# A change to a kernel

A Trainium2 kernel in Tile. Each change is traced through the code before it is run; then its result is given, and at the end why.

## The kernel

This version passes the check below.

~~~python
from contextlib import ExitStack
import numpy as np
import concourse.bass as bass
import concourse.tile as tile
from concourse import mybir
from concourse._compat import with_exitstack
F32 = mybir.dt.float32
AF = mybir.ActivationFunctionType
ALU = mybir.AluOpType
PSUM = bass.MemoryType.PSUM
DRAM = bass.MemoryType.DRAM
P = 128
C = 64
W = 128
HH = W // 2
N = 512
SEQ = N // W
NCH = W // SEQ
NS = 16
NQ = 4
NG = 4
NTAP = 4
EPS = 1e-5
LAG = 4
@with_exitstack
def tile_mamba2d_then_resblock(ctx: ExitStack, tc: tile.TileContext, x, par, gn, p_w, o_w, new_p, bn, cst, out):
    nc = tc.nc
    B = x.shape[0]
    FREE = HH * W
    NT = FREE // N
    const = ctx.enter_context(tc.tile_pool(name="const", bufs=1))
    dram = ctx.enter_context(tc.tile_pool(name="dram", bufs=1, space=DRAM))
    x1_d = dram.tile([B, P, FREE], F32, name="x1_d")
    c1_d = dram.tile([B, P, FREE], F32, name="c1_d")
    c2_d = dram.tile([B, P, FREE], F32, name="c2_d")
    w2_d = dram.tile([P, 9, P], F32, name="w2_d")
    def load(shape, src, name):
        t = const.tile(shape, F32, name=name)
        nc.sync.dma_start(out=t, in_=src)
        return t
    gmat = load([P, P], cst["gmat"], "gmat")
    gnw = load([P, 1], gn[0], "gnw")
    gnb = load([P, 1], gn[1], "gnb")
    bnp = [load([P, 1], v, f"bn{i}") for i, v in enumerate(bn)]
    w1 = const.tile([P, 9, P], F32, name="w1")
    st1 = const.tile([P, B, NT, 6], F32, name="st1")
    fold = const.tile([P, 32], F32, name="fold")
    wt = []
    with tc.tile_pool(name="prep", bufs=2) as prep, tc.tile_pool(name="prep_ps", bufs=2, space=PSUM) as prep_ps:
        ident = prep.tile([P, P], F32, name="ident", bufs=1)
        nc.sync.dma_start(out=ident, in_=cst["ident"])
        iv = ident.rearrange("p (c n) -> p n c", n=4)
        nc.vector.tensor_add(fold, iv[:, 0, :], iv[:, 1, :])
        nc.vector.tensor_add(fold, fold, iv[:, 2, :])
        nc.vector.tensor_add(fold, fold, iv[:, 3, :])
        for o, p in enumerate(par):
            inw = prep.tile([P, 2 * P], F32, name="inw")
            for hf in range(2):
                nc.sync.dma_start(out=inw[hf * C : (hf + 1) * C, :], in_=p["in_wT"])
            cw = prep.tile([P, NTAP, P], F32, name="cw")
            nc.scalar.dma_start(out=cw, in_=p["conv_wT"].partition_broadcast(P))
            wc = const.tile([P, 2, NTAP, P], F32, name=f"wc{o}")
            wz = const.tile([P, 2, P], F32, name=f"wz{o}")
            nc.vector.memset(wc, 0.0)
            nc.vector.memset(wz, 0.0)
            for hf in range(2):
                h = slice(hf * C, (hf + 1) * C)
                for j in range(NTAP):
                    nc.vector.tensor_mul(wc[h, hf, j, :], inw[h, 0:P], cw[h, j, :])
                nc.vector.tensor_copy(wz[h, hf, :], inw[h, P : 2 * P])
            xpr = prep.tile([4, P], F32, name="xpr")
            nc.sync.dma_start(out=xpr, in_=p["xp_w"][0:4, :])
            dtw = prep.tile([4, P], F32, name="dtw")
            nc.sync.dma_start(out=dtw, in_=p["dt_wT"])
            wd_ps = prep_ps.tile([P, P], F32, name="wd_ps")
            nc.tensor.matmul(wd_ps, xpr, dtw, start=True, stop=True)
            wd = const.tile([P, P], F32, name=f"wd{o}")
            nc.vector.tensor_copy(wd, wd_ps)
            xpT = const.tile([P, 4 + 2 * NS], F32, name=f"xpT{o}")
            nc.scalar.dma_start(out=xpT, in_=p["xp_wT"])
            wb = const.tile([P, NG, 32, 4], F32, name=f"wb{o}")
            for g in range(NG):
                nc.vector.tensor_copy(
                    wb[:, g], xpT[:, 4 + 4 * g : 8 + 4 * g].unsqueeze(1).to_broadcast([P, 32, 4])
                )
            A = const.tile([P, NQ, NG], F32, name=f"A{o}")
            av = p["A_log"].rearrange("(q c) (g n) -> q g c n", c=32, n=4)
            with nc.allow_non_contiguous_dma(reason="a few hundred elements, once"):
                for q in range(NQ):
                    for g in range(NG):
                        nc.scalar.dma_start(out=A[:, q, g : g + 1], in_=av[q, g].unsqueeze(2))
            nc.scalar.activation(A, A, AF.Exp)
            nc.vector.tensor_scalar(A, A, -1.0, None, ALU.mult)
            owT = prep.tile([P, C], F32, name="owT")
            nc.scalar.dma_start(out=owT, in_=p["out_wT"])
            wo = const.tile([P, 2, C], F32, name=f"wo{o}")
            for hf in range(2):
                nc.vector.tensor_scalar(wo[:, hf, :], owT, 0.25, None, ALU.mult)
            wt.append(
                dict(
                    wc=wc, wz=wz, wd=wd, wb=wb.rearrange("p g c n -> p (g c n)"), wbc=xpT[:, 4:], A=A, wo=wo,
                    conv_b=load([P, 1], p["conv_b"], f"conv_b{o}"),
                    dt_b=load([P, 1], p["dt_b"], f"dt_b{o}"),
                    D=load([P, 1], p["D"], f"D{o}"),
                )
            )
        NPAR = p_w.shape[0]
        npb = prep.tile([P, NPAR], F32, name="npb", bufs=1)
        nc.sync.dma_start(out=npb, in_=new_p.partition_broadcast(P))
        osc = prep.tile([P, 1], F32, name="osc", bufs=1)
        nc.vector.memset(osc, 1.0)
        nc.vector.tensor_copy(osc[C:P, :], npb[C:P, NPAR - 1 : NPAR])
        wacc = prep.tile([P, 9, C], F32, name="wacc", bufs=1)
        wflat = wacc.rearrange("p k c -> p (k c)")
        nc.scalar.dma_start(out=wflat, in_=o_w)
        nc.vector.tensor_scalar(wflat, wflat, osc, None, ALU.mult)
        PB = 8
        for i0 in range(0, NPAR, PB):
            pt = prep.tile([P, PB, 9 * C], F32, name="pt")
            nc.sync.dma_start(out=pt, in_=p_w[i0 : i0 + PB].rearrange("i p f -> p i f"))
            for i in range(PB):
                nc.vector.scalar_tensor_tensor(
                    wflat, pt[:, i, :], npb[:, i0 + i : i0 + i + 1], wflat, ALU.mult, ALU.add
                )
        w2s = prep.tile([P, 9, P], F32, name="w2s", bufs=1)
        for k, w in enumerate((w1, w2s)):
            nc.vector.memset(w, 0.0)
            for hf in range(2):
                nc.sync.dma_start(
                    out=w[hf * C : (hf + 1) * C, :, hf * C : (hf + 1) * C], in_=wacc[k * C : (k + 1) * C]
                )
        nc.sync.dma_start(out=w2_d, in_=w2s)
    def pooled(small, ps, mv, mat, tag):
        mean_ps, var_ps = ps
        nc.tensor.matmul(mean_ps, mat, mv[:, 0:1], start=True, stop=True)
        mean = small.tile([P, 1], F32, name=f"m_{tag}", tag="mean")
        nc.vector.tensor_copy(mean, mean_ps)
        dev = small.tile([P, 1], F32, name=f"d_{tag}", tag="dev")
        nc.vector.tensor_sub(dev, mv[:, 0:1], mean)
        v = small.tile([P, 1], F32, name=f"v_{tag}", tag="v")
        nc.vector.scalar_tensor_tensor(v, dev, dev, mv[:, 1:2], ALU.mult, ALU.add)
        nc.tensor.matmul(var_ps, mat, v, start=True, stop=True)
        ve = small.tile([P, 1], F32, name=f"ve_{tag}", tag="ve")
        nc.vector.tensor_scalar(ve, var_ps, EPS, None, ALU.add)
        sq = small.tile([P, 1], F32, name=f"sq_{tag}", tag="sq")
        nc.scalar.activation(sq, ve, AF.Sqrt)
        r = small.tile([P, 1], F32, name=f"r_{tag}", tag="r")
        nc.vector.reciprocal(r, sq)
        t = small.tile([P, 1], F32, name=f"t_{tag}", tag="t")
        nc.vector.tensor_mul(t, r, r)
        nc.vector.tensor_mul(t, t, ve)
        nc.vector.tensor_scalar(t, t, -0.5, 1.5, ALU.mult, ALU.add)
        nc.vector.tensor_mul(r, r, t)
        return mean, r
    def affine(small, mean, r, w, b, tag):
        s = small.tile([P, 1], F32, name=f"s_{tag}", tag="s")
        nc.vector.tensor_mul(s, r, w)
        t = small.tile([P, 1], F32, name=f"b_{tag}", tag="b")
        nc.vector.tensor_mul(t, mean, s)
        nc.vector.tensor_sub(t, b, t)
        return s, t
    with ExitStack() as st:
        big = st.enter_context(tc.tile_pool(name="big", bufs=1))
        rep = st.enter_context(tc.tile_pool(name="rep", bufs=2))
        unit = st.enter_context(tc.tile_pool(name="unit", bufs=8))
        work = st.enter_context(tc.tile_pool(name="work", bufs=2))
        small = st.enter_context(tc.tile_pool(name="small", bufs=2))
        scratch = st.enter_context(tc.tile_pool(name="scratch", bufs=2, space=DRAM))
        psa = st.enter_context(tc.tile_pool(name="psa", bufs=1, space=PSUM))
        psm = st.enter_context(tc.tile_pool(name="psm", bufs=1, space=PSUM))
        xt = big.tile([P, HH, W], F32, name="xt")
        xp = big.tile([P, HH, W], F32, name="xp")
        strips = []
        for k in range(2):
            strip = big.tile([P, SEQ + 2, W + 2], F32, name=f"strip{k}")
            nc.vector.memset(strip, 0.0)
            strips.append(strip)
        dAs = []
        for d in range(2):
            dA = psa.tile([P, 2, SEQ, W], F32, name=f"dA{d}")
            nc.vector.memset(dA, 0.0)
            dAs.append(dA)
        def load_image(b):
            xb = x[b].rearrange("p (h w) -> p h w", w=W)
            RB = HH // 8
            for k in range(8):
                nc.sync.dma_start(out=xt[:, k * RB : (k + 1) * RB, :], in_=xb[:, k * RB : (k + 1) * RB, :])
        def project(ps, lhsT, g, s, start, stop):
            ps = ps.rearrange("p (q t) -> p q t", t=W)
            if g["o"] == 0:
                hf, r = divmod(SEQ * g["i"], HH)
                lo, hi = max(s, 0), W + min(s, 0)
                nc.tensor.matmul(
                    ps[:, :, lo:hi], lhsT[hf], xt[:, r : r + SEQ, lo - s : hi - s], start=start, stop=stop
                )
                return
            for hf in range(2):
                lo, hi = max(hf * HH + s, 0), min((hf + 1) * HH + s, W)
                nc.tensor.matmul(
                    ps[:, :, lo:hi], lhsT[hf], g["xc"][:, :, lo - s - hf * HH : hi - s - hf * HH],
                    start=start and hf == 0, stop=stop and hf == 1, skip_group_check=True,
                )
        def prepare(g, before):
            w = wt[g["o"]]
            if g["o"] == 1:
                g["xc"] = work.tile([P, SEQ, HH], F32, name="xc", bufs=1)
                i = SEQ * g["i"]
                nc.scalar.copy(g["xc"], xt.rearrange("p h w -> p w h")[:, i : i + SEQ, :])
            yield
            cp = psm.tile([P, 2, N], F32, name="cp", tag="pt")
            for d in range(2):
                for s in range(NTAP):
                    j = NTAP - 1 - s
                    project(
                        cp[:, d, :], [w["wc"][:, 0, j, :], w["wc"][:, 1, j, :]], g,
                        s if d == 0 else -s, s == 0, s == NTAP - 1,
                    )
                    if s % 2:
                        yield
            u = work.tile([P, 2, N], F32, name="u")
            nc.scalar.activation(u, cp, AF.Silu, bias=w["conv_b"])
            if before is not None:
                nc.scalar.activation(before["sz"], before["sz"], AF.Silu)
            g["u"] = u
            yield
            dp = psm.tile([P, 2, N], F32, name="dp", tag="pt")
            for d in range(2):
                nc.tensor.matmul(dp[:, d, :], w["wd"], u[:, d, :], start=True, stop=True)
            yield
            zp = psa.tile([P, N], F32, name="zp", tag="b")
            project(zp, [w["wz"][:, 0, :], w["wz"][:, 1, :]], g, 0, True, True)
            g["sz"] = work.tile([P, N], F32, name="sz")
            nc.scalar.copy(g["sz"], zp)
            yield
            nc.scalar.activation(dp, dp, AF.Softplus, bias=w["dt_b"])
            yield
            dd = scratch.tile([2, 2, 32, NQ, N], F32, name="dd")
            def keep(k, v):
                for q in range(NQ):
                    nc.sync.dma_start(
                        out=dd[k, :, :, q, :].rearrange("d c t -> c d t"), in_=v[32 * q : 32 * (q + 1)]
                    )
            du = work.tile([P, 2, N], F32, name="du", tag="nat")
            nc.vector.tensor_mul(du, dp, u)
            keep(1, du)
            yield
            dl = work.tile([P, 2, N], F32, name="dl", tag="nat")
            nc.scalar.copy(dl, dp)
            keep(0, dl)
            yield
            bp = psm.tile([P, 2, N], F32, name="bp", tag="pt")
            for d in range(2):
                nc.tensor.matmul(bp[0 : 2 * NS, d, :], w["wbc"], u[:, d, :], start=True, stop=True)
            yield
            bc = work.tile([2 * NS, 2, N], F32, name="bc", tag="nat")
            nc.scalar.copy(bc, bp[0 : 2 * NS])
            bd = scratch.tile([2 * NS, 2, N], F32, name="bd")
            nc.sync.dma_start(out=bd, in_=bc)
            g.update(dd=dd, bd=bd)
            replicate(g, 0)
            yield
            b_tiles(g)
            yield
        def replicate(g, half):
            for d in range(2):
                for k in range(2):
                    t = rep.tile([P, 2, N], F32, name=f"rep{k}{d}")
                    src = g["dd"][k, d, :, 2 * half : 2 * half + 2, :].rearrange("c q t -> c (q t)")
                    nc.sync.dma_start(
                        out=t.rearrange("p q t -> p (q t)"), in_=src.unsqueeze(1).to_broadcast([32, 4, 2 * N])
                    )
                    g["dl du".split()[k], half, d] = t
        def c_rows(g, ng):
            t = rep.tile([P, 2, N], F32, name="c", bufs=4)
            src = g["bd"][NS + 4 * ng : NS + 4 * ng + 4].rearrange("n d t -> n (d t)")
            nc.sync.dma_start(out=t.rearrange("p d t -> p (d t)"), in_=src.partition_broadcast(32))
            return t
        def b_tiles(g):
            for ng in (0, 2):
                t = rep.tile([P, N], F32, name=f"b{ng}", bufs=1)
                src = g["bd"][4 * ng : 4 * ng + 4, 1, :]
                nc.sync.dma_start(out=t, in_=src.partition_broadcast(32))
                for half in range(2):
                    g["pb", 2 * NG * half + 2 * ng + 1] = t
        def where(r):
            half, k = divmod(r, 2 * NG)
            return half, k // 2, k % 2
        def by_pool(r):
            return r % 4 == 1
        def b_rows(g, r):
            half, ng, d = where(r)
            if by_pool(r):
                return
            pb = psa.tile([P, N], F32, name="pb", tag="b")
            nc.tensor.matmul(pb, wt[g["o"]]["wb"][:, P * ng : P * (ng + 1)], g["u"][:, d, :], start=True, stop=True)
            g["pb", r] = pb
        def decay(g, r):
            half, ng, d = where(r)
            dA = dAs[d]
            t = slice(1, W) if d == 0 else slice(0, W - 1)
            dl = g["dl", half, d].rearrange("p q (s t) -> p q s t", t=W)
            for j in range(2):
                nc.scalar.activation(
                    dA[:, j, :, t], dl[:, j, :, t], AF.Exp, scale=wt[g["o"]]["A"][:, 2 * half + j, ng : ng + 1]
                )
        def drive(g, r, engine):
            half, ng, d = where(r)
            s = unit.tile([P, 2, N], F32, name="s")
            pb = g.pop(("pb", r))
            engine.tensor_mul(s, g["du", half, d], pb.unsqueeze(1).to_broadcast([P, 2, N]))
            g["s", r] = s
        def scan(g, r):
            half, ng, d = where(r)
            a = dAs[d].rearrange("p j s t -> p (j s t)")
            s = g["s", r].rearrange("p j t -> p (j t)")
            if d == 0:
                nc.vector.tensor_tensor_scan(s, a, s, 0.0, ALU.mult, ALU.add)
            else:
                nc.vector.tensor_tensor_scan(s[:, ::-1], a[:, ::-1], s[:, ::-1], 0.0, ALU.mult, ALU.add)
        def weigh(g, r):
            s, c = g["s", r], g.pop(("c", r))
            nc.gpsimd.tensor_mul(s, s, c.unsqueeze(1).to_broadcast([P, 2, N]))
        def add_up(g, r):
            half, ng, d = where(r)
            if r == 0:
                g["yp"] = psa.tile([P, N], F32, name="yp")
            s = g.pop(("s", r))
            for j in range(2):
                q = 2 * half + j
                nc.tensor.matmul(
                    g["yp"][32 * q : 32 * (q + 1), :], fold, s[:, j, :], start=(ng == 0 and d == 0),
                    stop=(ng == NG - 1 and d == 1), skip_group_check=True,
                )
        def skip(g):
            g["y"] = work.tile([P, N], F32, name="y", tag="tok", bufs=3)
            nc.gpsimd.tensor_add(g["y"], g["u"][:, 0, :], g["u"][:, 1, :])
        def gate(g):
            y = g["y"]
            nc.vector.scalar_tensor_tensor(y, y, wt[g["o"]]["D"], g["yp"], ALU.mult, ALU.add)
            nc.gpsimd.tensor_mul(y, y, g["sz"])
        def emit(g):
            o, i, w = g["o"], g["i"], wt[g["o"]]
            op = psm.tile([P, 2, N], F32, name="op", tag="pt")[:, 0, :]
            nc.tensor.matmul(op, w["wo"].rearrange("p h c -> p (h c)"), g["y"], start=True, stop=True)
            yield
            o3 = op.rearrange("p (q t) -> p q t", t=W)
            if o == 0:
                hf, r = divmod(SEQ * i, HH)
                hs = slice(hf * C, (hf + 1) * C)
                nc.scalar.copy(xp[hs, r : r + SEQ, :], o3[hs])
            else:
                for hf in range(2):
                    hs = slice(hf * C, (hf + 1) * C)
                    v = xp[hs, :, SEQ * i : SEQ * (i + 1)].rearrange("p h w -> p w h")
                    nc.vector.tensor_add(v, o3[hs, :, hf * HH : (hf + 1) * HH], v)
                if i == 0:
                    stats[g["b"]] = small.tile([P, NCH, 6], F32, name="gst", bufs=1)
                nc.vector.bn_stats(stats[g["b"]][:, i, :], xp[:, :, SEQ * i : SEQ * (i + 1)])
            yield
        def normalize(b, stt):
            xf = xp.rearrange("p h w -> p (h w)")
            mv = small.tile([P, 2], F32, name="gmv")
            nc.vector.bn_aggr(mv, stt)
            ps = psm.tile([P, 2, N], F32, name="gps", tag="pt")
            mean, r = pooled(small, [ps[:, j, 0:1] for j in range(2)], mv, gmat, "gn")
            s, t = affine(small, mean, r, gnw, gnb, "gn")
            yield
            V = 2 * N
            for k in range(FREE // V):
                v = xf[:, V * k : V * (k + 1)]
                nc.scalar.activation(v, v, AF.Silu, bias=t, scale=s)
                if k % 2 == 0:
                    continue
                for j in range(4 * (k // 2), 4 * (k // 2) + 4):
                    xr = work.tile([P, N], F32, name="xr", tag="tok", bufs=3)
                    c = slice(N * j, N * (j + 1))
                    nc.sync.dma_start(out=xr, in_=x[b][:, c])
                    nc.gpsimd.tensor_add(xr, xr, xf[:, c])
                    nc.sync.dma_start(out=x1_d[b][:, c], in_=xr)
                    if j % 2:
                        yield
        def strip_of(b, t):
            x1 = x1_d[b].rearrange("p (h w) -> p h w", w=W)
            strip = strips[t % 2]
            lo, hi = max(SEQ * t - 1, 0), min(SEQ * (t + 1) + 1, HH)
            nc.sync.dma_start(out=strip[:, lo - SEQ * t + 1 : hi - SEQ * t + 1, 1 : W + 1], in_=x1[:, lo:hi, :])
            if t == 0:
                nc.vector.memset(strip[0:C, 0, :], 0.0)
                nc.sync.dma_start(out=strip[C:P, 0, 1 : W + 1], in_=x1[0:C, HH - 1, :])
            if t == NT - 1:
                nc.vector.memset(strip[C:P, SEQ + 1, :], 0.0)
                nc.sync.dma_start(out=strip[0:C, SEQ + 1, 1 : W + 1], in_=x1[C:P, 0, :])
        def conv1(b):
            for t in range(NT):
                if t == 0:
                    strip_of(b, 0)
                    yield
                if t + 1 < NT:
                    strip_of(b, t + 1)
                ps = psm.tile([P, 2, N], F32, name="cps", tag="pt")[:, 0, :]
                for k in range(9):
                    kh, kw = divmod(k, 3)
                    nc.tensor.matmul(
                        ps.rearrange("p (r w) -> p r w", w=W), w1[:, k, :],
                        strips[t % 2][:, kh : kh + SEQ, kw : kw + W], start=(k == 0), stop=(k == 8),
                    )
                    if k % 3 == 2:
                        yield
                nc.vector.bn_stats(st1[:, b, t, :], ps)
                cs = work.tile([P, N], F32, name="cs", tag="tok", bufs=3)
                nc.scalar.copy(cs, ps)
                nc.sync.dma_start(out=c1_d[b][:, t * N : (t + 1) * N], in_=cs)
                yield
        UN = 4 * NG
        PER = 2 * NCH
        PREP = (0, 1, 2, 3, 4, 5, 6, 7, 8, 9, 10, 11, 12, 13)
        OUT = 13
        CONV = (14, 15, 0, 1)
        gs = [dict(b=b, o=o, i=i) for b in range(B) for o in range(2) for i in range(NCH)]
        total = UN * len(gs)
        stats = {}
        pieces, norm, conv3, output = (iter(()) for _ in range(4))
        def at(s):
            return gs[s // UN], s % UN
        def fetch(s):
            if s < total and s % 2 == 0:
                g, r = at(s)
                t = c_rows(g, where(r)[1])
                for d in range(2):
                    g["c", r + d] = t[:, d, :]
        with tc.manual_schedule():
            load_image(0)
            for _ in prepare(gs[0], None):
                pass
            fetch(0)
            fetch(2)
            decay(*at(0))
            b_rows(*at(0))
            drive(*at(0), nc.vector)
            drive(*at(1), nc.gpsimd)
            for s in range(total + UN):
                n, r = divmod(s, UN)
                live = n < len(gs)
                prev = gs[n - 1] if n else None
                if r == 0:
                    for _ in pieces:
                        pass
                    pieces = prepare(gs[n + 1], gs[n]) if n + 1 < len(gs) else iter(())
                if r == 1 and live:
                    replicate(gs[n], 1)
                if s + 1 < total:
                    decay(*at(s + 1))
                    if not by_pool((s + 1) % UN):
                        drive(*at(s + 1), nc.vector)
                if s + 3 < total and by_pool((s + 3) % UN):
                    drive(*at(s + 3), nc.gpsimd)
                if live:
                    scan(*at(s))
                    weigh(*at(s))
                if r == LAG - 2 and prev:
                    skip(prev)
                if r == LAG and prev:
                    gate(prev)
                if s == total - 1:
                    nc.scalar.activation(gs[n]["sz"], gs[n]["sz"], AF.Silu)
                if s + 2 < total:
                    b_rows(*at(s + 2))
                if LAG <= s < total + LAG:
                    add_up(*at(s - LAG))
                if r in CONV and n % PER > 1 or r >= CONV[0] and n % PER == 1:
                    if r == CONV[0]:
                        next(output, None)
                    next(conv3, None)
                if r in PREP:
                    next(pieces, None)
                fetch(s + 4)
                if r == OUT and prev:
                    if n % PER == 1:
                        for _ in norm:
                            pass
                        next(conv3, None)
                    output = emit(prev)
                    next(output)
                elif r == OUT + 1:
                    next(output, None)
                    if n % PER == 0 and prev:
                        for _ in conv3:
                            pass
                        norm = normalize(prev["b"], stats.pop(prev["b"]))
                        conv3 = conv1(prev["b"])
                elif r == 8 and live and n % PER == PER - 2 and gs[n]["b"] + 1 < B:
                    load_image(gs[n]["b"] + 1)
                if n % PER == 0 and r > OUT + 1 or n % PER == 1 and r < OUT:
                    next(norm, None)
            for _ in norm:
                pass
            for _ in conv3:
                pass
    with ExitStack() as st:
        big = st.enter_context(tc.tile_pool(name="big2", bufs=1))
        stage = st.enter_context(tc.tile_pool(name="stage", bufs=3))
        small = st.enter_context(tc.tile_pool(name="small2", bufs=1))
        psm = st.enter_context(tc.tile_pool(name="psm2", bufs=1, space=PSUM))
        psw = st.enter_context(tc.tile_pool(name="psw2", bufs=3, space=PSUM))
        w2 = big.tile([P, 9, P], F32, name="w2")
        nc.sync.dma_start(out=w2, in_=w2_d)
        bmat = small.tile([P, P], F32, name="bmat")
        nc.sync.dma_start(out=bmat, in_=cst["bmat"])
        mv = small.tile([P, 2], F32, name="mv1")
        nc.vector.bn_aggr(mv, st1.rearrange("p b t s -> p (b t s)"))
        pps = psm.tile([P, 4], F32, name="pps")
        mean, r = pooled(small, [pps[:, 0:1], pps[:, 1:2]], mv, bmat, "bn1")
        s, t = affine(small, mean, r, bnp[0], bnp[1], "bn1")
        def halo(xp):
            nc.sync.dma_start(out=xp[0:C, HH + 1, 1 : W + 1], in_=xp[C:P, 1, 1 : W + 1])
            nc.scalar.dma_start(out=xp[C:P, 0, 1 : W + 1], in_=xp[0:C, HH, 1 : W + 1])
        def conv3x3(xp, w, stats, dst):
            for t in range(0, NT, 2):
                ps = psw.tile([P, 2, N], F32, name="cps")
                for j in range(2):
                    for k in range(9):
                        kh, kw = divmod(k, 3)
                        r = SEQ * (t + j) + kh
                        nc.tensor.matmul(
                            ps[:, j, :].rearrange("p (r w) -> p r w", w=W), w[:, k, :],
                            xp[:, r : r + SEQ, kw : kw + W], start=(k == 0), stop=(k == 8),
                        )
                    nc.vector.bn_stats(stats[:, t + j, :], ps[:, j, :])
                cs = stage.tile([P, 2 * N], F32, name="cs")
                nc.scalar.copy(cs, ps.rearrange("p j n -> p (j n)"))
                nc.sync.dma_start(out=dst[:, t * N : (t + 2) * N], in_=cs)
        xps = []
        for k in range(2):
            xp = big.tile([P, HH + 2, W + 2], F32, name=f"xp{k}")
            nc.vector.memset(xp, 0.0)
            xps.append(xp)
        st2 = small.tile([P, B, NT, 6], F32, name="st2")
        RB = HH // 4
        for b in range(B):
            xp = xps[b % 2]
            cb = c1_d[b].rearrange("p (h w) -> p h w", w=W)
            for k in range(4):
                ct = stage.tile([P, RB, W], F32, name="ct")
                nc.scalar.dma_start(out=ct, in_=cb[:, k * RB : (k + 1) * RB, :])
                nc.scalar.activation(
                    xp[:, 1 + k * RB : 1 + (k + 1) * RB, 1 : W + 1], ct, AF.Relu, bias=t, scale=s
                )
            halo(xp)
            conv3x3(xp, w2, st2[:, b], c2_d[b])
        mv2 = small.tile([P, 2], F32, name="mv2")
        nc.vector.bn_aggr(mv2, st2.rearrange("p b t s -> p (b t s)"))
        mean, r = pooled(small, [pps[:, 2:3], pps[:, 3:4]], mv2, bmat, "bn2")
        s, t = affine(small, mean, r, bnp[2], bnp[3], "bn2")
        CH = 2048
        for b in range(B):
            for k in range(0, FREE, CH):
                cc = stage.tile([P, CH], F32, name="cc")
                nc.sync.dma_start(out=cc, in_=c2_d[b, :, k : k + CH])
                xx = stage.tile([P, CH], F32, name="xx")
                nc.scalar.dma_start(out=xx, in_=x1_d[b, :, k : k + CH])
                nc.vector.scalar_tensor_tensor(cc, cc, s, xx, ALU.mult, ALU.add)
                nc.scalar.activation(cc, cc, AF.Relu, bias=t)
                nc.gpsimd.dma_start(out=out[b, :, k : k + CH], in_=cc)
def _constants():
    p = np.arange(P)
    sel = np.zeros((4, 2 * NS, 2 * NS), np.float32)
    sel[[0, 2, 3]] = np.eye(2 * NS)
    c = p % C
    gmat = np.where(c[:, None] // 16 == c[None, :] // 16, 1.0 / 32, 0.0).astype(np.float32)
    bmat = np.where(c[:, None] == c[None, :], 0.5, 0.0).astype(np.float32)
    return {"sel": sel.reshape(P, 2 * NS), "ident": np.eye(P, dtype=np.float32), "gmat": gmat, "bmat": bmat}
def kernel(**inputs):
    import concourse.bacc as bacc
    from concourse.bass_utils import run_bass_kernel_spmd as run
    inputs = {k: np.asarray(v) for k, v in inputs.items()}
    nc = bacc.Bacc("TRN2", target_bir_lowering=False, num_devices=1)
    arrays = {}
    def give(name, a):
        a = np.ascontiguousarray(a)
        arrays[name] = a
        return nc.dram_tensor(name, a.shape, mybir.dt.from_np(a.dtype), kind="ExternalInput").ap()
    def twice(v):
        return np.concatenate([v, v]).reshape(P, 1)
    x = inputs["x"]
    B = x.shape[0]
    xh = give("x_h", x.reshape(B, C, 2, HH, W).transpose(0, 2, 1, 3, 4).reshape(B, P, HH * W))
    par = []
    for o in ("row", "col"):
        g = {k: inputs[f"L0_conv_{o}_{k}"] for k in ("in_w", "conv_w", "conv_b", "xp_w", "dt_w", "dt_b", "A_log", "D", "out_w")}
        laid = {
            "in_wT": g["in_w"].T,
            "conv_wT": g["conv_w"][:, 0, :].T,
            "conv_b": g["conv_b"].reshape(P, 1),
            "xp_w": g["xp_w"],
            "xp_wT": g["xp_w"].T,
            "dt_wT": g["dt_w"].T,
            "dt_b": g["dt_b"].reshape(P, 1),
            "A_log": g["A_log"],
            "D": g["D"].reshape(P, 1),
            "out_wT": g["out_w"].T,
        }
        par.append({k: give(f"{o}_{k}", v) for k, v in laid.items()})
    gn = [give(f"gn_{k}", twice(inputs[f"L0_conv_gn_{k}"])) for k in ("w", "b")]
    pw = inputs["L1_conv_P_weight"]
    p_w = give("p_w", pw.reshape(-1, 2, C, C, 9).transpose(0, 1, 3, 4, 2).reshape(-1, P, 9 * C))
    o_w = give("o_w", inputs["L1_conv_origin_weight"].reshape(2, C, C, 9).transpose(0, 2, 3, 1).reshape(P, 9 * C))
    new_p = give("new_p", inputs["L1_conv_new_param"])
    bn = [give(f"{k}", twice(inputs[f"L1_conv_{k}"])) for k in ("bn1_gamma", "bn1_beta", "bn2_gamma", "bn2_beta")]
    cst = {k: give(f"cst_{k}", v) for k, v in _constants().items()}
    out = nc.dram_tensor("out_0", (B, P, HH * W), F32, kind="ExternalOutput").ap()
    with tile.TileContext(nc) as tc:
        tile_mamba2d_then_resblock(tc, xh, par, gn, p_w, o_w, new_p, bn, cst, out)
    r = run(nc, [arrays], core_ids=[0])
    got = r.results[0]["out_0"]
    return np.ascontiguousarray(got.reshape(B, 2, C, HH, W).transpose(0, 2, 1, 3, 4).reshape(B, C, W, W))
~~~

## The check

Each version is built for the chip and then run in the instruction-level simulator with its race detector on. The run must end, and the outputs must be finite and agree with the reference within bounds. A version can fail by a data race, a semaphore race, a deadlock, NaN or inf, wrong values, a read of memory that it has not written, or a refusal by the build. The simulator fills memory that was never written with NaN and refuses most reads of bytes that still belong to an earlier tile. Tile gives a tile its slot at its first write; tiles of one tag take their slots in the order in which the code first writes them, while other ready work may be reordered; a deadlock over slots is found when the kernel is built.

## Change 1, to the kernel above

~~~diff
--- before.py
+++ after.py
@@ -223,18 +223,23 @@
                 nc.scalar.activation(before["sz"], before["sz"], AF.Silu)
             g["u"] = u
             yield
+            bp = psm.tile([P, 2, N], F32, name="bp", tag="pt")
+            for d in range(2):
+                nc.tensor.matmul(bp[0 : 2 * NS, d, :], w["wbc"], u[:, d, :], start=True, stop=True)
+            yield
+            bc = work.tile([2 * NS, 2, N], F32, name="bc", tag="nat")
+            nc.scalar.copy(bc, bp[0 : 2 * NS])
+            bd = scratch.tile([2 * NS, 2, N], F32, name="bd")
+            nc.sync.dma_start(out=bd, in_=bc)
+            g["bd"] = bd
             dp = psm.tile([P, 2, N], F32, name="dp", tag="pt")
             for d in range(2):
                 nc.tensor.matmul(dp[:, d, :], w["wd"], u[:, d, :], start=True, stop=True)
             yield
-            zp = psa.tile([P, N], F32, name="zp", tag="b")
-            project(zp, [w["wz"][:, 0, :], w["wz"][:, 1, :]], g, 0, True, True)
-            g["sz"] = work.tile([P, N], F32, name="sz")
-            nc.scalar.copy(g["sz"], zp)
-            yield
             nc.scalar.activation(dp, dp, AF.Softplus, bias=w["dt_b"])
-            yield
-            dd = scratch.tile([2, 2, 32, NQ, N], F32, name="dd")
+            b_tile(g, 0)
+            yield
+            dd = g["dd"] = scratch.tile([2, 2, 32, NQ, N], F32, name="dd")
             def keep(k, v):
                 for q in range(NQ):
                     nc.sync.dma_start(
@@ -248,18 +253,13 @@
             nc.scalar.copy(dl, dp)
             keep(0, dl)
             yield
-            bp = psm.tile([P, 2, N], F32, name="bp", tag="pt")
-            for d in range(2):
-                nc.tensor.matmul(bp[0 : 2 * NS, d, :], w["wbc"], u[:, d, :], start=True, stop=True)
-            yield
-            bc = work.tile([2 * NS, 2, N], F32, name="bc", tag="nat")
-            nc.scalar.copy(bc, bp[0 : 2 * NS])
-            bd = scratch.tile([2 * NS, 2, N], F32, name="bd")
-            nc.sync.dma_start(out=bd, in_=bc)
-            g.update(dd=dd, bd=bd)
+            zp = psa.tile([P, N], F32, name="zp", tag="b")
+            project(zp, [w["wz"][:, 0, :], w["wz"][:, 1, :]], g, 0, True, True)
+            g["sz"] = work.tile([P, N], F32, name="sz")
+            nc.scalar.copy(g["sz"], zp)
+            yield
             replicate(g, 0)
-            yield
-            b_tiles(g)
+            b_tile(g, 2)
             yield
         def replicate(g, half):
             for d in range(2):
@@ -275,13 +275,11 @@
             src = g["bd"][NS + 4 * ng : NS + 4 * ng + 4].rearrange("n d t -> n (d t)")
             nc.sync.dma_start(out=t.rearrange("p d t -> p (d t)"), in_=src.partition_broadcast(32))
             return t
-        def b_tiles(g):
-            for ng in (0, 2):
-                t = rep.tile([P, N], F32, name=f"b{ng}", bufs=1)
-                src = g["bd"][4 * ng : 4 * ng + 4, 1, :]
-                nc.sync.dma_start(out=t, in_=src.partition_broadcast(32))
-                for half in range(2):
-                    g["pb", 2 * NG * half + 2 * ng + 1] = t
+        def b_tile(g, ng):
+            t = rep.tile([P, N], F32, name=f"b{ng}", bufs=1)
+            nc.sync.dma_start(out=t, in_=g["bd"][4 * ng : 4 * ng + 4, 1, :].partition_broadcast(32))
+            for half in range(2):
+                g["pb", 2 * NG * half + 2 * ng + 1] = t
         def where(r):
             half, k = divmod(r, 2 * NG)
             return half, k // 2, k % 2
@@ -365,20 +363,15 @@
             mean, r = pooled(small, [ps[:, j, 0:1] for j in range(2)], mv, gmat, "gn")
             s, t = affine(small, mean, r, gnw, gnb, "gn")
             yield
-            V = 2 * N
-            for k in range(FREE // V):
-                v = xf[:, V * k : V * (k + 1)]
-                nc.scalar.activation(v, v, AF.Silu, bias=t, scale=s)
-                if k % 2 == 0:
-                    continue
-                for j in range(4 * (k // 2), 4 * (k // 2) + 4):
-                    xr = work.tile([P, N], F32, name="xr", tag="tok", bufs=3)
-                    c = slice(N * j, N * (j + 1))
-                    nc.sync.dma_start(out=xr, in_=x[b][:, c])
-                    nc.gpsimd.tensor_add(xr, xr, xf[:, c])
-                    nc.sync.dma_start(out=x1_d[b][:, c], in_=xr)
-                    if j % 2:
-                        yield
+            for k in range(NT):
+                c = slice(N * k, N * (k + 1))
+                nc.scalar.activation(xf[:, c], xf[:, c], AF.Silu, bias=t, scale=s)
+                xr = work.tile([P, N], F32, name="xr", tag="tok", bufs=3)
+                nc.sync.dma_start(out=xr, in_=x[b][:, c])
+                yield
+                nc.gpsimd.tensor_add(xr, xr, xf[:, c])
+                nc.sync.dma_start(out=x1_d[b][:, c], in_=xr)
+                yield
         def strip_of(b, t):
             x1 = x1_d[b].rearrange("p (h w) -> p h w", w=W)
             strip = strips[t % 2]
@@ -391,12 +384,11 @@
                 nc.vector.memset(strip[C:P, SEQ + 1, :], 0.0)
                 nc.sync.dma_start(out=strip[0:C, SEQ + 1, 1 : W + 1], in_=x1[C:P, 0, :])
         def conv1(b):
-            for t in range(NT):
-                if t == 0:
-                    strip_of(b, 0)
-                    yield
-                if t + 1 < NT:
-                    strip_of(b, t + 1)
+            strip_of(b, 1)
+            yield
+            for t in [*range(1, NT), 0]:
+                if t:
+                    strip_of(b, (t + 1) % NT)
                 ps = psm.tile([P, 2, N], F32, name="cps", tag="pt")[:, 0, :]
                 for k in range(9):
                     kh, kw = divmod(k, 3)
@@ -413,8 +405,9 @@
                 yield
         UN = 4 * NG
         PER = 2 * NCH
-        PREP = (0, 1, 2, 3, 4, 5, 6, 7, 8, 9, 10, 11, 12, 13)
+        PREP = (0, 1, 2, 3, 4, 5, 6, 7, 8, 9, 10, 11, 12)
         OUT = 13
+        NORM = (5, 7)
         CONV = (14, 15, 0, 1)
         gs = [dict(b=b, o=o, i=i) for b in range(B) for o in range(2) for i in range(NCH)]
         total = UN * len(gs)
@@ -457,8 +450,8 @@
                 if live:
                     scan(*at(s))
                     weigh(*at(s))
-                if r == LAG - 2 and prev:
-                    skip(prev)
+                if r == UN - 2 and live:
+                    skip(gs[n])
                 if r == LAG and prev:
                     gate(prev)
                 if s == total - 1:
@@ -467,17 +460,17 @@
                     b_rows(*at(s + 2))
                 if LAG <= s < total + LAG:
                     add_up(*at(s - LAG))
-                if r in CONV and n % PER > 1 or r >= CONV[0] and n % PER == 1:
+                if r in CONV and n % PER > 3 or r >= CONV[0] and n % PER == 3:
                     if r == CONV[0]:
                         next(output, None)
                     next(conv3, None)
                 if r in PREP:
                     next(pieces, None)
+                if r in NORM and n % PER:
+                    next(norm, None)
                 fetch(s + 4)
                 if r == OUT and prev:
-                    if n % PER == 1:
-                        for _ in norm:
-                            pass
+                    if n % PER == 3:
                         next(conv3, None)
                     output = emit(prev)
                     next(output)
@@ -487,11 +480,10 @@
                         for _ in conv3:
                             pass
                         norm = normalize(prev["b"], stats.pop(prev["b"]))
+                        next(norm)
                         conv3 = conv1(prev["b"])
                 elif r == 8 and live and n % PER == PER - 2 and gs[n]["b"] + 1 < B:
                     load_image(gs[n]["b"] + 1)
-                if n % PER == 0 and r > OUT + 1 or n % PER == 1 and r < OUT:
-                    next(norm, None)
             for _ in norm:
                 pass
             for _ in conv3:
~~~

### Trace

1. Hunks, in order.
 - `prepare`: `bp`/`bc`/`bd` move ahead of `dp`; `zp`/`sz` move after `dl`; `b_tile` is called twice. Tags "pt" (PSUM), "b" (PSUM), "nat", `bd`, `dd`.
 - `b_tiles` becomes `b_tile(g, ng)`, tags `b0`/`b2` with bufs=1.
 - `normalize`: 16 chunks of N, two yields each, tag "tok", DRAM `x1_d`.
 - `conv1`: order 1..15 then 0; `strips`, `x1_d`.
 - Constants: `PREP` drops 13; `NORM = (5, 7)`.
 - `skip` moves to r == 14 of its own group.
 - The conv gate moves from n % PER == 1 to 3; `norm` advances at r 5 and 7; the drain of `norm` before conv is removed; `next(norm)` follows creation.

2. Yield count of `prepare`: 1 for `xc`, 4 for the conv taps, then `u`, `bp`, `dp`, Softplus with `b_tile(g, 0)`, `du`, `dl`, `zp`, and `replicate` with `b_tile(g, 2)`. That is 1+4+8 = 13. `PREP` has 13 entries, so everything is emitted by r = 12. The drain at r == 0 finds nothing more.

3. New names. `g["bd"]` is set before `b_tile(g, 0)` reads it. `g["dd"]` is set at the `du` piece, before `replicate(g, 0)`. `g["sz"]` is set at r = 11; it is read by the next `prepare` as `before` and at `gate`. For the first group, `prepare(gs[0], None)` runs to its end. All names are present.

4. Are the single-buffer `b0` and `b2` overwritten while the current group still uses them? Pool drives are issued three steps early for r in 1, 5, 9, 13. `b0` serves r = 1 and 9, the last issued at r = 6; the new `b0` is at r = 8. `b2` serves 5 and 13, the last issued at r = 10; the new one is at r = 12. Next-group drives: r = 1 is issued at r = 14, after `b0`; r = 5 is issued at r = 2, after `b2`. This closes on the emission order.

5. PSUM tag "b", one slot. `zp` now comes at r = 11. There `b_rows(*at(s + 2))` is for r = 13, which `by_pool` skips, and the `pb` of r = 12 was consumed by `drive(*at(s + 1), nc.vector)` earlier in the same step. `zp` is copied at once to `sz`; the next `pb` is r = 14, emitted at r = 12. No cycle over slots.

6. Tag "pt", one slot: `cp` at r 1..5, `bp` at 6 with its reader `bc` at 7 before `dp` is written, `dp` until `dl` at 10, `op` at 13 to 14, `cps` from 14 to r = 1. At r = 1 the conv `next` precedes `next(pieces)`, and it emits `bn_stats` and the copy of `ps` before `cp` is first written. `gps` at n % PER == 0 follows `next(output, None)` at r = 14. Closed.

7. `skip(gs[n])` at r = 14 reads `u`, which is live with bufs=2. "tok" has three slots: `y(n)` is written at r = 14 after `op` of `y(n-1)` was issued at r = 13. `xr` spans r 5 to 7, and `cs` ends at r = 1. At most two are live at once. Operands are SBUF on GpSimd, which is legal.

8. Now the streamed `normalize` against `conv1`. NT = 8192/512 = 16, SEQ = 4, NCH = 32, PER = 64. Chunk k covers rows 4k..4k+3. The generator is created at n % PER == 0, r = 14, and `next(norm)` runs only to the yield after `affine`. After that `if r in NORM and n % PER` gives two advances per group: the first does the Silu and loads `xr`, the second adds and stores to `x1_d`. So at offset 1 chunk 0 is stored, at offset 2 chunk 1, at offset 3 chunk 2 (r = 7), at offset 4 chunk 3 (r = 7).

9. Conv side. At offset 3, r = 13, `next(conv3, None)` issues `strip_of(b, 1)`: lo = 3, hi = 9, rows 3..8, chunks 0, 1, 2. All are stored by r = 7. That one closes.

10. At offset 3, r = 14, the gate `r >= CONV[0] and n % PER == 3` holds. The next advance enters t = 1 and runs `strip_of(b, (t + 1) % NT)`, which is strip 2: lo = 7, hi = min(13, 64) = 13, rows 7..12. Row 12 lies in chunk 3, whose store is emitted at offset 4, r = 7. Could the dependency tracking order the load after that store? The read comes first in program order, under `manual_schedule`, so the later store is only a write after a read. The load takes row 12 before any store.

11. Middle trip: at offset 4, r = 14, t = 2 loads strip 3, rows 11..16, needing chunk 4, stored at offset 5. Each tile uses four advances (r = 14, 15, 0, 1), one tile per group, so the lag of one chunk persists. At t = 14, strip 15 covers rows 59..63, and chunk 15 is stored at offset 16, r = 7; t = 14 begins at offset 16, r = 14, so that one is in time. Strip 0 is also late enough: it needs row 63 and rows 0..4. Strips 2 to 14 each read one row too early.

12. What is in that row? `x1_d` is allocated per image as `[B, P, FREE]` and only `normalize` writes it. For image 0 row 12 has never been written, and neither has it for any other image, since each has its own slice. The bytes are NaN fill. Strip 2 is then consumed by the matmuls of t = 2, and the NaN would spread into `st1` and `c1_d`.

13. When does this happen? It needs a group n = 64b + 3 following an image, so B of at least 2. The last image has no such group: its `norm` and then `conv3` drain after the loop, in safe order. The line giving B (`setup_inputs`) is left out, but `load_image(gs[n]["b"] + 1)` and the alternating `xps` are written for several images.

14. `conv1` parity: for t = 15, `strips[1]` is used while strip 0 goes to `strips[0]`, with its row 0 cleared for the first half. Sound.

15. Weighing: slots, names and PSUM order hold. The fault is `strip_of(b, 2)` reading row 12 of `x1_d` one group before its store, certain with B of 2 or more. It is first met as a read of never-written memory; NaN in the outputs would be its consequence.

Verdict before the run: it reads memory that it has not written, or goes out of bounds (chance of passing: 8 in 100).

### Result

The version produced NaN or inf.

~~~text
NonfiniteError: x1_d_60 has 16384 nan elements, 16.666666666666664%
~~~

## Trying a fix

Step 10 found it. The read of `x1_d` spans 128 partitions × 6 rows × 128 = 98304 elements; the 16384 NaNs, 16.67%, are one row: row 12 in rows 7..12. Starting `conv3` one group later supplies stored rows for strips 2 to 14.

~~~diff
--- before.py
+++ after.py
@@ -461,5 +461,5 @@
                 if LAG <= s < total + LAG:
                     add_up(*at(s - LAG))
-                if r in CONV and n % PER > 3 or r >= CONV[0] and n % PER == 3:
+                if r in CONV and n % PER > 4 or r >= CONV[0] and n % PER == 4:
                     if r == CONV[0]:
                         next(output, None)
@@ -471,5 +471,5 @@
                 fetch(s + 4)
                 if r == OUT and prev:
-                    if n % PER == 3:
+                    if n % PER == 4:
                         next(conv3, None)
                     output = emit(prev)
~~~

Tile t now loads strip t + 1 at offset t + 3, r = 14, while its newest chunk, at most t + 2, is stored at offset t + 3, r = 7. Four advances per tile and the PSUM order stay, and the 16 tiles end far before offset 64. The first fault may have hidden another in the streamed `normalize`; but chunk k leaves `xp` at offset k + 1, r = 7, before `emit` overwrites those rows at r = 14. Chance of passing: 90 in 100.

The patched version passed the check.

The run confirms that moving both tests of `n % PER` to 4 cures the fault; the patched version was not run on a chip. No later fault showed in this check. It gives up one group of the overlap: `conv1` ends a group later for every image but the last, and strip 1, already in time, moves too. The streamed `normalize` stays. The gate and the first call moved together, so neither hunk is proven alone.

## Why change 1 failed

The rule, from the code, is that a load emitted before the store of its bytes cannot receive them: Tile orders the later store behind the load, not the load behind the store. It decides the case because tile t loads strip t + 1, whose last row, 4(t + 2), lies in chunk t + 2. In the passing kernel every store was emitted before the first `next(conv3, None)`. A chip would be harmed too: the load would take old DRAM contents (not run).

The trace in hindsight. The forecast of failure and its cause were right; the class it named, a read of memory not written, differs from the class of the result, NaN or inf, because the unwritten row showed as its NaN fill. Steps 8 to 11 decided it, and they hold: strips 2 to 14 are each one row early and strip 15 is in time. Step 13 rested on a left-out line for the number of images; the result settles that at least two are run, since a single image would drain `norm` before `conv3`. The slot and PSUM closures of steps 4 to 7 are supported by the patched version passing in the simulator.

To carry over. When a drained producer becomes a streamed one, compare for each tile the step that stores the last row its consumer reads, halo row included, with the step that issues the load; check a middle tile as well as the first.
